# A change to a kernel

A Trainium2 kernel in raw Bass. Each change is traced through the code before it is run; then its result is given, and at the end why.

## The inputs

From the reference program:

~~~python
kernel_name = 'mk_seq_postln_d2_jaxref_r8_0cbe8a'
~~~

The reference program's inputs, by name, type and shape:

~~~text
L0_attn_x: float32 [8, 256, 128]
L0_attn_key_w: float32 [128, 128]
L0_attn_key_b: float32 [128]
L0_attn_vq_w: float32 [256, 128]
L0_attn_out_w: float32 [128, 128]
L0_attn_out_b: float32 [128]
L0_ffn_W: float32 [8, 128, 128]
L0_ffn_b: float32 [8, 128]
L0_ffn_logits: float32 [8]
L0_ffn_u: float32 [8]
L1_attn_projection_1nck: float32 [1, 16, 128, 8]
L1_attn_halves: float32 [16, 28]
L1_attn_diagonals_nk: float32 [16, 8]
L1_attn_mixer_w: float32 [128, 128]
L1_attn_mixer_b: float32 [128]
L1_ffn_w1_w: float32 [512, 128]
L1_ffn_w1_s: float32 [512]
L1_ffn_w2_w: float32 [512, 128]
L1_ffn_w2_s: float32 [512]
L1_ffn_h1_w: float32 [512, 512]
L1_ffn_h1_s: float32 [512]
L1_ffn_h2_w: float32 [512, 512]
L1_ffn_h2_s: float32 [512]
L1_ffn_w3_w: float32 [128, 512]
L1_ffn_w3_s: float32 [128]
~~~

## The kernel

This version passes the check below. Parts that the changes do not touch are left out, as marked.

~~~python
from contextlib import ExitStack
import concourse.bass as bass
from concourse import mybir
F32 = mybir.dt.float32
F32R = mybir.dt.float32r
I32 = mybir.dt.int32
ALU = mybir.AluOpType
ACT = mybir.ActivationFunctionType
AX_X = mybir.AxisListType.X
P = 128
SEQS, SEQ = 8, 256
GS = 2
T = GS * SEQ
NT = T // P
NG = SEQS // GS
TPS = SEQ // P
HEADS, HD = 16, 8
OPS = 8
HID = 512
NH = HID // P
EPS = 1e-5
STATES = 4
CREDIT = 1
PJ, RP, B4, B5, C6, C7, LOW = 4, HD, 5, 4, 2 * NH + 1, 2 * NH + 1, 2 * NH
def nth(group, per_group, k):
    return group * per_group + k
PACKS = (
# ... lines 28 to 36 left out
def first(group):
    return isinstance(group, int) and group == 0
MLP_PACKS = ("mlp", "hidden1", "hidden2")
MLP_COLUMNS = {"mlp": 2 * HID + NH * P, "hidden1": NH * HID, "hidden2": NH * HID}
def build(nc, x_tok, x_chan, packs, out):
    with ExitStack() as ctx:
        def sb(name, shape, dt=F32):
            return ctx.enter_context(nc.sbuf_tensor(name, shape, dt))
        def bank(name):
            return ctx.enter_context(nc.psum_tensor(name, [P, T], F32))
        def sem(name):
            return ctx.enter_context(nc.semaphore(name))
        pack_sb, view = {}, {}
        for pack, parts in PACKS:
            pack_sb[pack] = sb(pack + "_pack", [P, sum(n for _, n in parts)])
            at = 0
            for name, n in parts:
                view[name] = pack_sb[pack][:, at:at + n]
                at += n
        def cut(name, n):
            return view[name].rearrange("p (k c) -> p k c", k=n)
        key_w_sb, value_w_sb, query_w_sb, key_b_sb = view["key_w"], view["value_w"], view["query_w"], view["key_b"]
        rep_sb, blocks_sb, ident_sb = cut("rep", HD), view["blocks"], view["ident"]
        out_w_sb, out_w_rep_sb, out_b_sb = view["out_w"], cut("out_w_rep", HD), view["out_b"]
# ... lines 61 to 73 left out
        rep_r = sb("rep_r", [P, HD, P], F32R)
        s1_sb, s2_sb, h1s_sb, h2s_sb, s3_sb = view["s1"], view["s2"], view["h1s"], view["h2s"], view["s3"]
        power = sb("power", [P, NT])
        route = sb("route", [P, 16, OPS])
        chosen_w, chosen_b = sb("chosen_w", [P, P]), sb("chosen_b", [P, P])
        proj_metric = sb("proj_metric", [P, P])
        xT, xt = sb("xT", [P, T]), sb("xt", [P, T])
        res0 = sb("res0", [P, T])
        keep = sb("keep", [P, T])
        query = sb("query", [P, T])
        value = sb("value", [P, GS, SEQ + 1])
        dvalue = sb("dvalue", [P, T])
        dvalue_parts = [sb(f"dvalue_{which}", [P, T], F32R) for which in ("high", "low")]
        state = sb("state", [P, STATES, T])
        read = sb("read", [P, HD, T])
        direct = sb("direct", [P, T])
        total = [sb(f"total{n}", [P, T]) for n in range(4)]
        stats = [sb(f"stats{n}", [P, NT, 6]) for n in range(4)]
        moments = [sb(f"moments{n}", [P, NT, 2]) for n in range(4)]
        varied = [sb(f"varied{n}", [P, NT]) for n in range(4)]
        rstd = [sb(f"rstd{n}", [P, NT]) for n in range(4)]
        normed = [sb(f"normed{n}", [P, T]) for n in range(4)]
        x1T, x2T = sb("x1T", [P, T]), sb("x2T", [P, T])
        x3T_parts = [sb(f"x3T_{which}", [P, T], F32R) for which in ("high", "low")]
        res1, res2, res3 = sb("res1", [P, T]), sb("res2", [P, T]), sb("res3", [P, T])
        heads, moved = sb("heads", [P, T]), sb("moved", [P, T])
# ... lines 100 to 103 left out
        hid_parts = [even, odd, even]
        narrowed = gate[:, 0, :]
        rep_bank = [bank("rep_bank0"), bank("rep_bank1")]
        y1_bank, pj_bank = bank("y1_bank"), bank("pj_bank")
        b4_bank, b5_bank = bank("b4_bank"), bank("b5_bank")
        c_bank = [bank("c6_bank"), bank("c7_bank")]
        loaded = {pack: sem(pack + "_loaded") for pack, _ in PACKS}
        xT_loaded, xt_loaded, stored = sem("xT_loaded"), sem("xt_loaded"), sem("stored")
        const_ready, route_step, chosen_ready, pm_ready, pm_copied = (
            sem("const_ready"), sem("route_step"), sem("chosen_ready"), sem("pm_ready"), sem("pm_copied"))
        pj_ready, pj_free = sem("pj_ready"), sem("pj_free")
        dv_ready, rep_ready, scan_done, read_ready, y1_ready = (
            sem("dv_ready"), sem("rep_ready"), sem("scan_done"), sem("read_ready"), sem("y1_ready"))
        b_ready, b4_free, b5_free = sem("b_ready"), sem("b4_free"), sem("b5_free")
# ... lines 118 to 122 left out
        dv_step, rep_cast = sem("dv_step"), sem("rep_cast")
        res_ready = [sem(f"res{n}_ready") for n in range(4)]
# ... lines 125 to 129 left out
        ln_out = [sem(f"ln{n}_out") for n in range(4)]
        def tile(j):
            return slice(j * P, (j + 1) * P)
        def steps(step, eng):
            step(0, None, None)
            step(1, 0, None)
            with eng.Fori(0, NG - 2) as c:
                step(c + 2, c + 1, c)
            step(None, NG - 1, NG - 2)
            step(None, None, NG - 1)
        block = ctx.enter_context(nc.Block())
        @block.sync
        def _(sp):
            def load_pack(pack):
                sp.dma_start(pack_sb[pack][:], packs[pack]).then_inc(loaded[pack], 16)
            load_pack("project")
            def load(a):
                sp.dma_start(xT[:], x_chan[:, bass.ts(a, T)]).then_inc(xT_loaded, 16)
                sp.dma_start(xt[:].rearrange("p (j c) -> p j c", j=NT),
                             x_tok[bass.ts(a, NT), :, :].rearrange("j p c -> p j c")).then_inc(xt_loaded, 16)
            def step(a, b, c):
                if a is not None:
                    if not first(a):
                        sp.wait_ge(pj_ready, nth(a, PJ, -1))
                        sp.wait_ge(res_ready[0], a)
                    load(a)
                    if first(a):
                        for pack, _ in PACKS[1:]:
                            load_pack(pack)
                if c is not None:
                    sp.wait_ge(ln_out[3], nth(c, 1, 1))
                    sp.dma_start(out[bass.ts(c, NT), :, :].rearrange("j p c -> p j c"),
                                 normed[3][:].rearrange("p (j c) -> p j c", j=NT)).then_inc(stored, 16)
            steps(step, sp)
            sp.wait_ge(stored, 16 * NG)
        @block.gpsimd
        def _(pool):
            nc.gpsimd.memset(value[:], 0.0).then_inc(const_ready, 1)
            nc.gpsimd.memset(power[:], -0.5).then_inc(const_ready, 1)
            nc.gpsimd.memset(ones[:], 1.0).then_inc(const_ready, 1)
            pool.wait_ge(const_ready, 3)
            def residual(n, group, out_, in_, bias):
                view = "p (j c) -> p j c"
                nc.gpsimd.tensor_tensor(out_[:].rearrange(view, j=NT), in_[:].rearrange(view, j=NT),
                                        bias[:].unsqueeze(1).to_broadcast([P, NT, P]), ALU.add).then_inc(res_ready[n], 1)
            def inverse_std(n, group):
                pool.wait_ge(ln_varied[n], nth(group, 1, 1))
                nc.gpsimd.tensor_tensor(rstd[n][:], varied[n][:], power[:], ALU.pow).then_inc(ln_rstd[n], 1)
            def cut_weights():
                for i, pack in enumerate(MLP_PACKS):
                    pool.wait_ge(high_ready, i + 1)
                    nc.gpsimd.tensor_tensor(part[pack][1][:], pack_sb[pack][:], part[pack][0][:].bitcast(F32),
                                            ALU.subtract).then_inc(low_cut, 1)
            def low_part(c, layer, m):
                k = (layer - 1) * NH + m
                per = (C6, C7)[m % 2]
                pool.wait_ge(c_free[m % 2], nth(c, per, NH + k // 2 + 1) + CREDIT)
                nc.gpsimd.tensor_tensor(hid_parts[layer][1][:, m, :], hid[:, m, :],
                                        hid_parts[layer][0][:, m, :].bitcast(F32), ALU.subtract).then_inc(low_ready, 1)
            def step(a, b, c):
                if b is not None:
                    pool.wait_ge(ln_out[0], nth(b, 1, 1))
                    if first(b):
                        pool.wait_ge(chosen_ready, 2)
                    residual(1, b, res1, normed[0], chosen_b)
                if a is not None:
                    pool.wait_ge(xt_loaded, nth(a, 16, 16))
                    if first(a):
                        pool.wait_ge(loaded["attend"], 16)
                    residual(0, a, res0, xt, out_b_sb)
                if b is not None:
                    inverse_std(1, b)
                    pool.wait_ge(ln_out[1], nth(b, 1, 1))
                    if first(b):
                        pool.wait_ge(loaded["metric"], 16)
                    residual(2, b, res2, normed[1], mixer_b_sb)
                if c is not None:
                    for m in range(NH):
                        low_part(c, 1, m)
                    low_part(c, 2, 0)
                if a is not None:
                    if first(a):
                        cut_weights()
                    inverse_std(0, a)
                if b is not None:
                    inverse_std(2, b)
                if c is not None:
                    for m in range(1, NH):
                        low_part(c, 2, m)
                    inverse_std(3, c)
            steps(step, pool)
        @block.scalar
        def _(act):
            def routing():
                act.wait_ge(loaded["routed"], 16)
                act.wait_ge(route_step, 1)
                nc.scalar.activation(route[:, 1, :], route[:, 0, :], ACT.Exp, accum_out=route[:, 2, 0:1]).then_inc(route_step, 1)
                nc.scalar.activation(route[:, 3, :], noise_sb[:], ACT.Ln).then_inc(route_step, 1)
                act.wait_ge(route_step, 3)
                nc.scalar.activation(route[:, 4, 0:1], route[:, 2, 0:1], ACT.Ln).then_inc(route_step, 1)
                nc.scalar.activation(route[:, 5, :], route[:, 3, :], ACT.Ln, scale=-1.0).then_inc(route_step, 1)
                act.wait_ge(pm_ready, 1)
                nc.scalar.copy(proj_metric[:], b5_bank[:, 0:P]).then_inc(pm_copied, 1)
            def projection(a, k, out_, func, bias=0.0):
                act.wait_ge(pj_ready, nth(a, PJ, k))
                nc.scalar.activation(out_, pj_bank[:] if k != 2 else pj_bank[:].rearrange("p (s t) -> p s t", s=GS),
                                     func, bias=bias).then_inc(pj_free, 1)
            def move(b, k, out_, bank_, free, n=T):
                act.wait_ge(b_ready, nth(b, B4 + B5, k))
                nc.scalar.copy(out_, bank_[:, 0:n]).then_inc(free, 1)
            def silu(c, m):
                act.wait_ge(c_ready[0], nth(c, C6, m + 1))
                nc.scalar.activation(gate[:, m, :], c_bank[0][:], ACT.Silu, scale=s1_sb[:, m:m + 1]).then_inc(c_free[0], 1)
            def split_weights():
                for pack in MLP_PACKS:
                    act.wait_ge(loaded[pack], 16)
                    nc.scalar.copy(part[pack][0][:], pack_sb[pack][:]).then_inc(high_ready, 1)
                for i, pack in enumerate(MLP_PACKS):
                    act.wait_ge(low_cut, i + 1)
                    nc.scalar.activation(pack_sb[pack][:], part[pack][1][:].bitcast(F32), ACT.Abs,
                                         accum_out=low_sums[:, i:i + 1]).then_inc(low_summed, 1)
            def gelu(c, layer, m):
                per = (C6, C7)[m % 2]
                act.wait_ge(c_ready[m % 2], nth(c, per, NH + (layer - 1) * NH // 2 + m // 2 + 1))
                scale = (h1s_sb, h2s_sb)[layer - 1][:, m:m + 1]
                nc.scalar.activation(hid[:, m, :], c_bank[m % 2][:], ACT.Gelu, scale=scale)
                nc.scalar.activation(hid_parts[layer][0][:, m, :], c_bank[m % 2][:], ACT.Gelu,
                                     scale=scale).then_inc(c_free[m % 2], 1)
            def step(a, b, c):
                if b is not None:
                    move(b, 1, x1T[:], b4_bank, b4_free)
                if c is not None:
                    act.wait_ge(ln_out[2], nth(c, 1, 1))
                    act.wait_ge(c_free[1], nth(c, C7, 0) + CREDIT)
                    nc.scalar.copy(res3[:], normed[2][:]).then_inc(res_ready[3], 1)
                if a is not None:
                    if first(a):
                        act.wait_ge(loaded["project"], 16)
                        act.wait_ge(loaded["scales"], 16)
                        act.wait_ge(const_ready, 3)
                    else:
                        act.wait_ge(scan_done, nth(a, RP, 0))
                    projection(a, 1, keep[:], ACT.Sigmoid, bias=key_b_sb[:, 0:1])
                    projection(a, 2, value[:, :, 1:SEQ + 1], ACT.Copy)
                    if first(a):
                        act.wait_ge(loaded["attend"], 16)
                        nc.scalar.copy(rep_r[:], rep_sb[:]).then_inc(rep_cast, 1)
                if c is not None:
                    silu(c, 0)
                    silu(c, 1)
                if a is not None:
                    if not first(a):
                        act.wait_ge(read_ready, nth(a, RP, 0))
                    projection(a, 3, query[:], ACT.Copy)
                    if first(a):
                        routing()
                        split_weights()
                if c is not None:
                    silu(c, 2)
                    silu(c, 3)
                    gelu(c, 1, 0)
                if b is not None:
                    move(b, 3, x2T[:], b4_bank, b4_free)
                if c is not None:
                    gelu(c, 1, 1)
                if b is not None:
                    move(b, 4, heads[:], b5_bank, b5_free)
                    move(b, 5, moved[:], b4_bank, b4_free)
                if c is not None:
                    gelu(c, 1, 2)
                    gelu(c, 1, 3)
                if b is not None:
                    move(b, 7, mixed[:].rearrange("p s c -> p (s c)"), b4_bank, b4_free, GS * P)
                if c is not None:
                    for m in range(NH):
                        gelu(c, 2, m)
                if b is not None:
                    move(b, 9, x3T_parts[0][:], b4_bank, x3_high)
                if c is not None:
                    act.wait_ge(c_ready[0], nth(c, C6, C6))
                    nc.scalar.activation(narrowed[:], c_bank[0][:], ACT.Copy, scale=s3_sb[:, 0:1]).then_inc(c_free[0], 1)
            steps(step, act)
        @block.vector
        def _(dve):
            def routing():
                v = nc.vector
                done = [0]
                def link(ins, to):
                    ins.then_inc(route_step, 1)
                    dve.wait_ge(route_step, to)
                dve.wait_ge(loaded["routed"], 16)
                v.reduce_max(route[:, 6, 0:1], logits_sb[:], AX_X).then_inc(chosen_ready, 1)
                dve.wait_ge(chosen_ready, 1)
                v.tensor_scalar(route[:, 0, :], logits_sb[:], route[:, 6, 0:1], None, ALU.subtract).then_inc(route_step, 1)
                dve.wait_ge(route_step, 5)
                link(v.tensor_scalar(route[:, 7, :], route[:, 0, :], route[:, 4, 0:1], None, ALU.subtract), 6)
                link(v.tensor_tensor(route[:, 8, :], route[:, 7, :], route[:, 5, :], ALU.subtract), 7)
                link(v.reduce_max(route[:, 9, 0:1], route[:, 8, :], AX_X), 8)
                link(v.tensor_scalar(route[:, 10, :], route[:, 8, :], route[:, 9, 0:1], None, ALU.is_equal), 9)
                link(v.tensor_tensor(route[:, 11, :], route[:, 10, :], rank_sb[:], ALU.mult), 10)
                link(v.reduce_max(route[:, 12, 0:1], route[:, 11, :], AX_X), 11)
                link(v.tensor_scalar(route[:, 13, :], route[:, 11, :], route[:, 12, 0:1], None, ALU.is_equal), 12)
                at = 12
                for o in range(OPS):
                    for dst, src in ((chosen_w, ffn_w_sb), (chosen_b, ffn_b_sb)):
                        hot = route[:, 13, o:o + 1]
                        if o == 0:
                            ins = v.tensor_scalar(dst[:], src[:, o, :], hot, None, ALU.mult)
                        else:
                            ins = v.scalar_tensor_tensor(dst[:], src[:, o, :], hot, dst[:], ALU.mult, ALU.add)
                        ins.then_inc(route_step, 1)
                        at += 1
                    dve.wait_ge(route_step, at)
                v.memset(route[:, 14, :], 0.0).then_inc(chosen_ready, 1)
            def low_parts_flag():
                dve.wait_ge(flag_ready, 1)
                nc.vector.reduce_max(route[:, 15, 0:1], b5_bank[:, P:P + len(MLP_PACKS)], AX_X).then_inc(flag_ready, 1)
                dve.wait_ge(flag_ready, 2)
                nc.vector.tensor_scalar(low_flag[:], route[:, 15, 0:1], 0.0, None, ALU.is_gt).then_inc(flag_ready, 1)
            def norm_stats(n, group, ready, value_, bank_, free):
                dve.wait_ge(ready, value_)
                dve.wait_ge(res_ready[n], nth(group, 1, 1))
                ins = nc.vector.tensor_tensor(total[n][:], bank_[:], (res0, res1, res2, res3)[n][:], ALU.add)
                ins.then_inc(ln_sum[n], 1)
                dve.wait_ge(ln_sum[n], nth(group, 1, 1))
                norm_moments(n, group)
            def norm_moments(n, group):
                for j in range(NT):
                    ins = nc.vector.bn_stats(stats[n][:, j, :], total[n][:, tile(j)])
                ins.then_inc(ln_stats[n], 1)
                dve.wait_ge(const_ready, 3)
                dve.wait_ge(ln_stats[n], nth(group, 1, 1))
                for j in range(NT):
                    ins = nc.vector.bn_aggr(moments[n][:, j, :], stats[n][:, j, :])
                ins.then_inc(ln_moments[n], 1)
                dve.wait_ge(ln_moments[n], nth(group, 1, 1))
                nc.vector.tensor_scalar(varied[n][:], moments[n][:, :, 1], EPS, None, ALU.add).then_inc(ln_varied[n], 1)
            def norm_out(n, group):
                dve.wait_ge(ln_rstd[n], nth(group, 1, 1))
                if n == 2 and not first(group):
                    dve.wait_ge(res_ready[3], group)
                for j in range(NT):
                    ins = nc.vector.tensor_scalar(normed[n][:, tile(j)], total[n][:, tile(j)], moments[n][:, j, 0:1],
                                                  rstd[n][:, j:j + 1], ALU.subtract, ALU.mult)
                ins.then_inc(ln_out[n], 1)
            def scan(a, e):
                dve.wait_ge(rep_ready, nth(a, RP, e + 1))
                if e == 0:
                    dve.wait_ge(pj_free, nth(a, PJ, 1))
                if not first(a) or e >= STATES:
                    dve.wait_ge(read_ready, nth(a, RP, e + 1 - STATES))
                for s in range(GS):
                    at = slice(s * SEQ, (s + 1) * SEQ)
                    ins = nc.vector.tensor_tensor_scan(state[:, e % STATES, at], rep_bank[e % 2][:, at], keep[:, at], 0.0,
                                                       ALU.add, ALU.mult)
                ins.then_inc(scan_done, 1)
            def read_state(a, e):
                dve.wait_ge(scan_done, nth(a, RP, e + 1))
                if e == 0:
                    dve.wait_ge(pj_free, nth(a, PJ, 3))
                nc.vector.tensor_tensor(read[:, e, :], state[:, e % STATES, :], query[:], ALU.mult).then_inc(read_ready, 1)
            def product(c, m):
                dve.wait_ge(c_ready[1], nth(c, C7, m + 1))
                dve.wait_ge(c_free[0], nth(c, C6, m + 1) + CREDIT)
                nc.vector.scalar_tensor_tensor(hid[:, m, :], c_bank[1][:], s2_sb[:, m:m + 1], gate[:, m, :],
                                               ALU.mult, ALU.mult).then_inc(c_free[1], 1)
            def product_parts(c, half):
                at = slice(half * NH // 2, (half + 1) * NH // 2)
                dve.wait_ge(c_free[1], nth(c, C7, (half + 1) * NH // 2) + CREDIT)
                nc.vector.tensor_copy(hid_parts[0][0][:, at, :], hid[:, at, :]).then_inc(parts_step, 1)
                dve.wait_ge(parts_step, nth(c, 2, half + 1))
                nc.vector.tensor_tensor(hid_parts[0][1][:, at, :], hid[:, at, :],
                                        hid_parts[0][0][:, at, :].bitcast(F32), ALU.subtract).then_inc(hid0_ready, 1)
            def step(a, b, c):
                if c is not None:
                    product(c, 0)
                if a is not None:
                    if first(a):
                        dve.wait_ge(const_ready, 3)
                    dve.wait_ge(pj_free, nth(a, PJ, 2))
                    nc.vector.tensor_tensor(dvalue[:].rearrange("p (s t) -> p s t", s=GS), value[:, :, 0:SEQ],
                                            value[:, :, 1:SEQ + 1], ALU.subtract).then_inc(dv_step, 1)
                    dve.wait_ge(dv_step, nth(a, 2, 1))
                    nc.vector.tensor_copy(dvalue_parts[0][:], dvalue[:]).then_inc(dv_step, 1)
                    dve.wait_ge(dv_step, nth(a, 2, 2))
                    nc.vector.tensor_tensor(dvalue_parts[1][:], dvalue[:], dvalue_parts[0][:].bitcast(F32),
                                            ALU.subtract).then_inc(dv_ready, 1)
                if c is not None:
                    product(c, 1)
# ... lines 419 to 423 left out
                    product(c, 3)
                    product_parts(c, 1)
                if a is not None:
                    dve.wait_ge(pj_ready, nth(a, PJ, 4))
                    nc.vector.tensor_tensor(direct[:].rearrange("p (s t) -> p s t", s=GS),
                                            pj_bank[:].rearrange("p (s t) -> p s t", s=GS),
                                            value[:, :, 1:SEQ + 1], ALU.mult).then_inc(pj_free, 1)
                    scan(a, 0)
                    scan(a, 1)
                    read_state(a, 0)
# ... lines 434 to 447 left out
                        read_state(a, e - 1)
                    read_state(a, HD - 1)
                if first(a):
                    routing()
                if b is not None:
                    norm_stats(2, b, b_ready, nth(b, B4 + B5, 8), b5_bank, b5_free)
                if a is not None:
# ... lines 455 to 465 left out
                if c is not None:
# ... lines 467 to 471 left out
                    if not first(c):
                        dve.wait_ge(stored, 16 * c)
                    norm_out(3, c)
            steps(step, dve)
        @block.tensor
        def _(pe):
            def proj_step(a, k, w, src):
                if not first(a) or k > 1:
                    pe.wait_ge(pj_free, nth(a, PJ, k - 1))
                nc.tensor.matmul(pj_bank[:], w[:], src[:], start=True, stop=True).then_inc(pj_ready, 1)
            def replicate(a, e):
                if e == 0:
                    pe.wait_ge(dv_ready, nth(a, 1, 1))
                if not first(a) or e >= 2:
                    pe.wait_ge(scan_done, nth(a, RP, e - 1))
                nc.tensor.matmul(rep_bank[e % 2][:], rep_r[:, e, :], dvalue_parts[0][:], start=True, stop=False)
                nc.tensor.matmul(rep_bank[e % 2][:], rep_r[:, e, :], dvalue_parts[1][:], start=False,
                                 stop=True).then_inc(rep_ready, 1)
            def attend(a, e):
                pe.wait_ge(read_ready, nth(a, RP, e + 1))
                if e == 0 and not first(a):
                    pe.wait_ge(ln_sum[0], a)
                for j in range(NT):
                    nc.tensor.matmul(y1_bank[:, tile(j)], read[:, e, tile(j)], out_w_rep_sb[:, e, :],
                                     start=(e == 0 and j == 0), stop=False, skip_group_check=True)
            def attend_direct(a):
                pe.wait_ge(pj_free, nth(a, PJ, 4))
                for j in range(NT):
                    ins = nc.tensor.matmul(y1_bank[:, tile(j)], direct[:, tile(j)], out_w_sb[:],
                                           start=False, stop=(j == NT - 1), skip_group_check=True)
                ins.then_inc(y1_ready, 1)
            def transposes(b, n):
                pe.wait_ge(ln_out[n], nth(b, 1, 1))
                for j in range(NT):
                    ins = nc.tensor.transpose(b4_bank[:, tile(j)], normed[n][:, tile(j)], ident_sb[:])
                ins.then_inc(b_ready, 1)
            def per_tile(bank_, src, w):
                for j in range(NT):
                    ins = nc.tensor.matmul(bank_[:, tile(j)], src[:, tile(j)], w(j), start=True, stop=True)
                return ins
# ... lines 512 to 522 left out
            def swiglu(c, m):
                for i, w in ((0, w1_parts), (1, w2_parts)):
                    pe.wait_ge(c_free[i], nth(c, (C6, C7)[i], m) + CREDIT)
                    by_parts(c_bank[i], [[w[n][:, tile(m)]] for n in range(2)],
                             [[x3T_parts[n][:]] for n in range(2)]).then_inc(c_ready[i], 1)
            def hidden(c, layer, m):
                at = NH + (layer - 1) * NH // 2
                if m == 0:
                    if layer == 1:
                        pe.wait_ge(hid0_ready, nth(c, 2, 2))
                    else:
                        pe.wait_ge(low_ready, nth(c, LOW, NH))
                pe.wait_ge(c_free[m % 2], nth(c, (C6, C7)[m % 2], at + m // 2) + CREDIT)
                by_parts(c_bank[m % 2], [[w[:, k, tile(m)] for k in range(NH)] for w in h_parts[layer - 1]],
                         [[x[:, k, :] for k in range(NH)] for x in hid_parts[layer - 1]]).then_inc(c_ready[m % 2], 1)
            def narrow(c):
                pe.wait_ge(low_ready, nth(c, LOW, LOW))
                by_parts(c_bank[0], [[w[:, k, :] for k in range(NH)] for w in w3_parts],
                         [[x[:, k, :] for k in range(NH)] for x in hid_parts[2]]).then_inc(c_ready[0], 1)
            def turn_back(c):
                pe.wait_ge(c_free[0], nth(c, C6, C6) + CREDIT)
                for j in range(NT):
                    ins = nc.tensor.transpose(c_bank[1][:, tile(j)], narrowed[:, tile(j)], ident_sb[:])
                ins.then_inc(c_ready[1], 1)
            def step(a, b, c):
                if a is not None:
                    if first(a):
                        pe.wait_ge(loaded["project"], 16)
                    pe.wait_ge(xT_loaded, nth(a, 16, 16))
                    proj_step(a, 1, key_w_sb, xT)
                if b is not None:
                    if not first(b):
                        pe.wait_ge(b4_free, nth(b, B4, 0))
                    transposes(b, 0)
                if a is not None:
                    proj_step(a, 2, value_w_sb, xT)
                if c is not None:
                    pe.wait_ge(b4_free, nth(c, B4, B4))
                    swiglu(c, 0)
                if b is not None:
                    if not first(b):
                        pe.wait_ge(ln_sum[2], nth(b, 1, 0))
                    pe.wait_ge(b4_free, nth(b, B4, 1))
                    per_tile(b5_bank, x1T, lambda j: chosen_w[:]).then_inc(b_ready, 1)
                if c is not None:
                    swiglu(c, 1)
                if a is not None:
                    proj_step(a, 3, query_w_sb, xT)
                if c is not None:
                    swiglu(c, 2)
                if a is not None:
                    proj_step(a, 4, blocks_sb, query)
                    if first(a):
                        pe.wait_ge(loaded["attend"], 16)
                        pe.wait_ge(rep_cast, 1)
                    replicate(a, 0)
                    replicate(a, 1)
                if c is not None:
                    swiglu(c, 3)
                    hidden(c, 1, 0)
                if a is not None:
                    replicate(a, 2)
                    attend(a, 0)
                if b is not None:
                    transposes(b, 1)
                if c is not None:
                    hidden(c, 1, 1)
                if b is not None:
                    pe.wait_ge(b4_free, nth(b, B4, 2))
                    per_tile(b5_bank, x2T, lambda j: proj_sb[:]).then_inc(b_ready, 1)
                    nc.tensor.matmul(b4_bank[:], proj_metric[:], x2T[:], start=True, stop=True).then_inc(b_ready, 1)
                if a is not None:
                    replicate(a, 3)
                    attend(a, 1)
                if c is not None:
                    hidden(c, 1, 2)
                if a is not None:
                    replicate(a, 4)
                    attend(a, 2)
                if b is not None:
                    pe.wait_ge(b5_free, nth(b, B5 - 2, 1))
                    for s in range(GS):
                        for j in range(TPS):
# ... lines 606 to 611 left out
                if a is not None:
                    replicate(a, 5)
                    attend(a, 3)
                if b is not None:
                    pe.wait_ge(b4_free, nth(b, B4, 3))
                    pe.wait_ge(b5_free, nth(b, B5 - 2, 2))
                    for s in range(GS):
                        ins = nc.tensor.matmul(b4_bank[:, tile(s)], gram[:, s, :], mixer_w_sb[:], start=True, stop=True)
                    ins.then_inc(b_ready, 1)
                if a is not None:
                    replicate(a, 6)
                    attend(a, 4)
                if c is not None:
                    hidden(c, 2, 0)
                if b is not None:
                    pe.wait_ge(b4_free, nth(b, B4, 4))
                    per_tile(b5_bank, moved, lambda j: mixed[:, j // TPS, :]).then_inc(b_ready, 1)
                if a is not None:
# ... lines 630 to 636 left out
                    attend_direct(a)
                if first(a):
                    pe.wait_ge(loaded["metric"], 16)
                    nc.tensor.matmul(b5_bank[:, 0:P], proj_t_sb[:], metric_sb[:], start=True,
                                     stop=True).then_inc(pm_ready, 1)
                    pe.wait_ge(pm_copied, 1)
                    pe.wait_ge(chosen_ready, 2)
                    pe.wait_ge(low_summed, len(MLP_PACKS))
                    nc.tensor.matmul(b5_bank[:, P:P + len(MLP_PACKS)], ones[:], low_sums[:, 0:len(MLP_PACKS)],
                                     start=True, stop=True).then_inc(flag_ready, 1)
                    pe.wait_ge(flag_ready, 3)
                    has_low.append(nc.tensor.value_load(low_flag[0:1, 0:1], min_val=0, max_val=1))
# ... lines 649 to 660 left out
def kernel(L0_attn_x, L0_attn_key_w, L0_attn_key_b, L0_attn_vq_w, L0_attn_out_w, L0_attn_out_b, L0_ffn_W, L0_ffn_b,
# ... lines 662 to 667 left out
    def rows(v):
        return np.broadcast_to(np.asarray(v).reshape(1, -1), (P, np.asarray(v).size))
    def per_chunk(v):
        return np.asarray(v).reshape(NH, P).T
    def contracted(w):
        return np.asarray(w).T.reshape(NH, P, -1).transpose(1, 0, 2)
# ... lines 674 to 682 left out
    metric = np.zeros((HEADS, HD, HEADS, HD), np.float32)
    upper, lower = np.triu_indices(HD, k=1)
    for h in range(HEADS):
        metric[h, upper, h, lower] = np.asarray(L1_attn_halves)[h]
        metric[h, lower, h, upper] = np.asarray(L1_attn_halves)[h]
        metric[h, np.arange(HD), h, np.arange(HD)] = np.asarray(L1_attn_diagonals_nk)[h]
    proj = np.asarray(L1_attn_projection_1nck)[0].transpose(1, 0, 2).reshape(P, P)
    parts = {
        "key_w": np.asarray(L0_attn_key_w).T,
        "key_b": np.asarray(L0_attn_key_b).reshape(P, 1),
        "value_w": vq[:P].T,
        "query_w": vq[P:].T,
        "out_w": out_t,
# ... lines 696 to 722 left out
    for pack, names in PACKS:
# ... lines 724 to 726 left out
    ins = {name: nc.dram_tensor(name, a.shape, mybir.dt.from_np(a.dtype), kind="ExternalInput").ap()
           for name, a in arrays.items()}
    out = nc.dram_tensor("out", arrays["x_tok"].shape, F32, kind="ExternalOutput").ap()
# ... lines 730 to 733 left out
~~~

## The check

Each version is built for the chip and then run in the instruction-level simulator with its race detector on. The run must end, and the outputs must be finite and agree with the reference within bounds. A version can fail by a data race, a semaphore race, a deadlock, NaN or inf, wrong values, a read of memory that it has not written, or a refusal by the build. The simulator fills memory that was never written with NaN and refuses most reads of bytes that still belong to an earlier tile.

## Change 1, to the kernel above

~~~diff
--- before.py
+++ after.py
@@ -20,8 +20,10 @@
 NH = HID // P
 EPS = 1e-5
 STATES = 4
+READS = 4
 CREDIT = 1
-PJ, RP, B4, B5, C6, C7, LOW = 4, HD, 5, 4, 2 * NH + 1, 2 * NH + 1, 2 * NH
+RP, B4, B5, C6, C7, LOW = HD, 5, 4, 2 * NH + 1, 2 * NH + 1, 2 * NH
+PROJECTIONS = 3
 def nth(group, per_group, k):
     return group * per_group + k
 PACKS = (
@@ -46,9 +48,12 @@
             return ctx.enter_context(nc.psum_tensor(name, [P, T], F32))
         def sem(name):
             return ctx.enter_context(nc.semaphore(name))
+        shared = [sb(f"shared{n}", [P, NH * HID + 3 * OPS]) for n in range(2)]
         pack_sb, view = {}, {}
         for pack, parts in PACKS:
-            pack_sb[pack] = sb(pack + "_pack", [P, sum(n for _, n in parts)])
+            n = sum(n for _, n in parts)
+            pack_sb[pack] = (shared[0][:, 0:n] if pack in ("routed", "hidden1") else
+                             shared[1][:, 0:n] if pack == "hidden2" else sb(pack + "_pack", [P, n])[:])
             at = 0
             for name, n in parts:
                 view[name] = pack_sb[pack][:, at:at + n]
@@ -77,15 +82,15 @@
         route = sb("route", [P, 16, OPS])
         chosen_w, chosen_b = sb("chosen_w", [P, P]), sb("chosen_b", [P, P])
         proj_metric = sb("proj_metric", [P, P])
-        xT, xt = sb("xT", [P, T]), sb("xt", [P, T])
+        xT, xt = shared[1], sb("xt", [P, T])
         res0 = sb("res0", [P, T])
-        keep = sb("keep", [P, T])
-        query = sb("query", [P, T])
-        value = sb("value", [P, GS, SEQ + 1])
+        keep = sb("keep", [P, NG * T])
+        query = sb("query", [P, NG * T])
+        value = sb("value", [P, SEQS, SEQ + 1])
         dvalue = sb("dvalue", [P, T])
         dvalue_parts = [sb(f"dvalue_{which}", [P, T], F32R) for which in ("high", "low")]
         state = sb("state", [P, STATES, T])
-        read = sb("read", [P, HD, T])
+        read = sb("read", [P, READS, T])
         direct = sb("direct", [P, T])
         total = [sb(f"total{n}", [P, T]) for n in range(4)]
         stats = [sb(f"stats{n}", [P, NT, 6]) for n in range(4)]
@@ -93,7 +98,8 @@
         varied = [sb(f"varied{n}", [P, NT]) for n in range(4)]
         rstd = [sb(f"rstd{n}", [P, NT]) for n in range(4)]
         normed = [sb(f"normed{n}", [P, T]) for n in range(4)]
-        x1T, x2T = sb("x1T", [P, T]), sb("x2T", [P, T])
+        x1T = sb("x1T", [P, T])
+        x2T = x1T
         x3T_parts = [sb(f"x3T_{which}", [P, T], F32R) for which in ("high", "low")]
         res1, res2, res3 = sb("res1", [P, T]), sb("res2", [P, T]), sb("res3", [P, T])
         heads, moved = sb("heads", [P, T]), sb("moved", [P, T])
@@ -104,14 +110,17 @@
         hid_parts = [even, odd, even]
         narrowed = gate[:, 0, :]
         rep_bank = [bank("rep_bank0"), bank("rep_bank1")]
-        y1_bank, pj_bank = bank("y1_bank"), bank("pj_bank")
+        y1_bank = bank("y1_bank")
         b4_bank, b5_bank = bank("b4_bank"), bank("b5_bank")
+        proj_bank = [bank("proj_bank"), b4_bank]
         c_bank = [bank("c6_bank"), bank("c7_bank")]
         loaded = {pack: sem(pack + "_loaded") for pack, _ in PACKS}
-        xT_loaded, xt_loaded, stored = sem("xT_loaded"), sem("xt_loaded"), sem("stored")
+        xT_loaded = [sem(f"xT{g}_loaded") for g in range(NG)]
+        xt_loaded, stored = sem("xt_loaded"), sem("stored")
         const_ready, route_step, chosen_ready, pm_ready, pm_copied = (
             sem("const_ready"), sem("route_step"), sem("chosen_ready"), sem("pm_ready"), sem("pm_copied"))
-        pj_ready, pj_free = sem("pj_ready"), sem("pj_free")
+        proj_ready, proj_out = sem("proj_ready"), sem("proj_out")
+        sum_ready, direct_ready, attended = sem("sum_ready"), sem("direct_ready"), sem("attended")
         dv_ready, rep_ready, scan_done, read_ready, y1_ready = (
             sem("dv_ready"), sem("rep_ready"), sem("scan_done"), sem("read_ready"), sem("y1_ready"))
         b_ready, b4_free, b5_free = sem("b_ready"), sem("b4_free"), sem("b5_free")
@@ -142,25 +151,29 @@
         def _(sp):
             def load_pack(pack):
                 sp.dma_start(pack_sb[pack][:], packs[pack]).then_inc(loaded[pack], 16)
+            def load_tokens(g):
+                sp.dma_start(xt[:].rearrange("p (j c) -> p j c", j=NT),
+                             x_tok[bass.ts(g, NT), :, :].rearrange("j p c -> p j c")).then_inc(xt_loaded, 16)
             load_pack("project")
-            def load(a):
-                sp.dma_start(xT[:], x_chan[:, bass.ts(a, T)]).then_inc(xT_loaded, 16)
-                sp.dma_start(xt[:].rearrange("p (j c) -> p j c", j=NT),
-                             x_tok[bass.ts(a, NT), :, :].rearrange("j p c -> p j c")).then_inc(xt_loaded, 16)
-            def step(a, b, c):
-                if a is not None:
-                    if not first(a):
-                        sp.wait_ge(pj_ready, nth(a, PJ, -1))
-                        sp.wait_ge(res_ready[0], a)
-                    load(a)
-                    if first(a):
-                        for pack, _ in PACKS[1:]:
-                            load_pack(pack)
-                if c is not None:
-                    sp.wait_ge(ln_out[3], nth(c, 1, 1))
-                    sp.dma_start(out[bass.ts(c, NT), :, :].rearrange("j p c -> p j c"),
-                                 normed[3][:].rearrange("p (j c) -> p j c", j=NT)).then_inc(stored, 16)
-            steps(step, sp)
+            for g in range(NG):
+                at = slice(g * T, (g + 1) * T)
+                sp.dma_start(xT[:, at], x_chan[:, at]).then_inc(xT_loaded[g], 16)
+                if g == 0:
+                    load_pack("attend")
+            load_tokens(0)
+            for pack in ("routed", "scales", "metric", "mlp"):
+                load_pack(pack)
+            sp.wait_ge(proj_ready, PROJECTIONS * NG)
+            load_pack("hidden2")
+            sp.wait_ge(chosen_ready, 2)
+            load_pack("hidden1")
+            with sp.Fori(1, NG) as g:
+                sp.wait_ge(res_ready[0], g)
+                load_tokens(g)
+            with sp.Fori(0, NG) as g:
+                sp.wait_ge(ln_out[3], nth(g, 1, 1))
+                sp.dma_start(out[bass.ts(g, NT), :, :].rearrange("j p c -> p j c"),
+                             normed[3][:].rearrange("p (j c) -> p j c", j=NT)).then_inc(stored, 16)
             sp.wait_ge(stored, 16 * NG)
         @block.gpsimd
         def _(pool):
@@ -230,10 +243,22 @@
                 nc.scalar.activation(route[:, 5, :], route[:, 3, :], ACT.Ln, scale=-1.0).then_inc(route_step, 1)
                 act.wait_ge(pm_ready, 1)
                 nc.scalar.copy(proj_metric[:], b5_bank[:, 0:P]).then_inc(pm_copied, 1)
-            def projection(a, k, out_, func, bias=0.0):
-                act.wait_ge(pj_ready, nth(a, PJ, k))
-                nc.scalar.activation(out_, pj_bank[:] if k != 2 else pj_bank[:].rearrange("p (s t) -> p s t", s=GS),
-                                     func, bias=bias).then_inc(pj_free, 1)
+            def projections():
+                for n in range(PROJECTIONS * NG):
+                    g, k = divmod(n, PROJECTIONS)
+                    bank_ = proj_bank[n % 2]
+                    act.wait_ge(proj_ready, n + 1)
+                    if k == 0:
+                        ins = nc.scalar.activation(keep[:, g * T:(g + 1) * T], bank_[:], ACT.Sigmoid, bias=key_b_sb)
+                    elif k == 1:
+                        ins = nc.scalar.copy(value[:, g * GS:(g + 1) * GS, 1:SEQ + 1],
+                                             bank_[:].rearrange("p (s t) -> p s t", s=GS))
+                    else:
+                        ins = nc.scalar.copy(query[:, g * T:(g + 1) * T], bank_[:])
+                    ins.then_inc(proj_out, 1)
+                    if n == 1:
+                        act.wait_ge(loaded["attend"], 16)
+                        nc.scalar.copy(rep_r[:], rep_sb).then_inc(rep_cast, 1)
             def move(b, k, out_, bank_, free, n=T):
                 act.wait_ge(b_ready, nth(b, B4 + B5, k))
                 nc.scalar.copy(out_, bank_[:, 0:n]).then_inc(free, 1)
@@ -262,28 +287,16 @@
                     act.wait_ge(ln_out[2], nth(c, 1, 1))
                     act.wait_ge(c_free[1], nth(c, C7, 0) + CREDIT)
                     nc.scalar.copy(res3[:], normed[2][:]).then_inc(res_ready[3], 1)
-                if a is not None:
-                    if first(a):
-                        act.wait_ge(loaded["project"], 16)
-                        act.wait_ge(loaded["scales"], 16)
-                        act.wait_ge(const_ready, 3)
-                    else:
-                        act.wait_ge(scan_done, nth(a, RP, 0))
-                    projection(a, 1, keep[:], ACT.Sigmoid, bias=key_b_sb[:, 0:1])
-                    projection(a, 2, value[:, :, 1:SEQ + 1], ACT.Copy)
-                    if first(a):
-                        act.wait_ge(loaded["attend"], 16)
-                        nc.scalar.copy(rep_r[:], rep_sb[:]).then_inc(rep_cast, 1)
+                if first(a):
+                    act.wait_ge(loaded["project"], 16)
+                    act.wait_ge(const_ready, 3)
+                    projections()
+                    routing()
+                    act.wait_ge(loaded["scales"], 16)
+                    split_weights()
                 if c is not None:
                     silu(c, 0)
                     silu(c, 1)
-                if a is not None:
-                    if not first(a):
-                        act.wait_ge(read_ready, nth(a, RP, 0))
-                    projection(a, 3, query[:], ACT.Copy)
-                    if first(a):
-                        routing()
-                        split_weights()
                 if c is not None:
                     silu(c, 2)
                     silu(c, 3)
@@ -374,20 +387,19 @@
                 ins.then_inc(ln_out[n], 1)
             def scan(a, e):
                 dve.wait_ge(rep_ready, nth(a, RP, e + 1))
-                if e == 0:
-                    dve.wait_ge(pj_free, nth(a, PJ, 1))
                 if not first(a) or e >= STATES:
                     dve.wait_ge(read_ready, nth(a, RP, e + 1 - STATES))
                 for s in range(GS):
                     at = slice(s * SEQ, (s + 1) * SEQ)
-                    ins = nc.vector.tensor_tensor_scan(state[:, e % STATES, at], rep_bank[e % 2][:, at], keep[:, at], 0.0,
-                                                       ALU.add, ALU.mult)
+                    ins = nc.vector.tensor_tensor_scan(state[:, e % STATES, at], rep_bank[e % 2][:, at],
+                                                       keep[:, bass.ds(a * T + s * SEQ, SEQ)], 0.0, ALU.add, ALU.mult)
                 ins.then_inc(scan_done, 1)
             def read_state(a, e):
                 dve.wait_ge(scan_done, nth(a, RP, e + 1))
-                if e == 0:
-                    dve.wait_ge(pj_free, nth(a, PJ, 3))
-                nc.vector.tensor_tensor(read[:, e, :], state[:, e % STATES, :], query[:], ALU.mult).then_inc(read_ready, 1)
+                if not first(a) or e >= READS:
+                    dve.wait_ge(attended, nth(a, RP, e + 1 - READS))
+                nc.vector.tensor_tensor(read[:, e % READS, :], state[:, e % STATES, :], query[:, bass.ts(a, T)],
+                                        ALU.mult).then_inc(read_ready, 1)
             def product(c, m):
                 dve.wait_ge(c_ready[1], nth(c, C7, m + 1))
                 dve.wait_ge(c_free[0], nth(c, C6, m + 1) + CREDIT)
@@ -406,9 +418,10 @@
                 if a is not None:
                     if first(a):
                         dve.wait_ge(const_ready, 3)
-                    dve.wait_ge(pj_free, nth(a, PJ, 2))
-                    nc.vector.tensor_tensor(dvalue[:].rearrange("p (s t) -> p s t", s=GS), value[:, :, 0:SEQ],
-                                            value[:, :, 1:SEQ + 1], ALU.subtract).then_inc(dv_step, 1)
+                        dve.wait_ge(proj_out, 2)
+                    seqs = bass.ts(a, GS)
+                    nc.vector.tensor_tensor(dvalue[:].rearrange("p (s t) -> p s t", s=GS), value[:, seqs, 0:SEQ],
+                                            value[:, seqs, 1:SEQ + 1], ALU.subtract).then_inc(dv_step, 1)
                     dve.wait_ge(dv_step, nth(a, 2, 1))
                     nc.vector.tensor_copy(dvalue_parts[0][:], dvalue[:]).then_inc(dv_step, 1)
                     dve.wait_ge(dv_step, nth(a, 2, 2))
@@ -424,10 +437,12 @@
                     product(c, 3)
                     product_parts(c, 1)
                 if a is not None:
-                    dve.wait_ge(pj_ready, nth(a, PJ, 4))
+                    dve.wait_ge(sum_ready, nth(a, 1, 1))
+                    if first(a):
+                        dve.wait_ge(proj_out, 3)
                     nc.vector.tensor_tensor(direct[:].rearrange("p (s t) -> p s t", s=GS),
-                                            pj_bank[:].rearrange("p (s t) -> p s t", s=GS),
-                                            value[:, :, 1:SEQ + 1], ALU.mult).then_inc(pj_free, 1)
+                                            proj_bank[0][:].rearrange("p (s t) -> p s t", s=GS),
+                                            value[:, bass.ts(a, GS), 1:SEQ + 1], ALU.mult).then_inc(direct_ready, 1)
                     scan(a, 0)
                     scan(a, 1)
                     read_state(a, 0)
@@ -448,6 +463,7 @@
                         read_state(a, e - 1)
                     read_state(a, HD - 1)
                 if first(a):
+                    dve.wait_ge(proj_out, PROJECTIONS * NG)
                     routing()
                 if b is not None:
                     norm_stats(2, b, b_ready, nth(b, B4 + B5, 8), b5_bank, b5_free)
@@ -475,10 +491,22 @@
             steps(step, dve)
         @block.tensor
         def _(pe):
-            def proj_step(a, k, w, src):
-                if not first(a) or k > 1:
-                    pe.wait_ge(pj_free, nth(a, PJ, k - 1))
-                nc.tensor.matmul(pj_bank[:], w[:], src[:], start=True, stop=True).then_inc(pj_ready, 1)
+            def project(n):
+                g, k = divmod(n, PROJECTIONS)
+                if k == 0:
+                    pe.wait_ge(xT_loaded[g], 16)
+                if n >= 2:
+                    pe.wait_ge(proj_out, n - 1)
+                if n == 4:
+                    pe.wait_ge(direct_ready, 1)
+                nc.tensor.matmul(proj_bank[n % 2][:], (key_w_sb, value_w_sb, query_w_sb)[k],
+                                 xT[:, g * T:(g + 1) * T], start=True, stop=True).then_inc(proj_ready, 1)
+            def sum_query(a):
+                pe.wait_ge(proj_out, 3 if first(a) else PROJECTIONS * NG)
+                if not first(a):
+                    pe.wait_ge(direct_ready, a)
+                nc.tensor.matmul(proj_bank[0][:], blocks_sb, query[:, bass.ts(a, T)], start=True,
+                                 stop=True).then_inc(sum_ready, 1)
             def replicate(a, e):
                 if e == 0:
                     pe.wait_ge(dv_ready, nth(a, 1, 1))
@@ -492,10 +520,11 @@
                 if e == 0 and not first(a):
                     pe.wait_ge(ln_sum[0], a)
                 for j in range(NT):
-                    nc.tensor.matmul(y1_bank[:, tile(j)], read[:, e, tile(j)], out_w_rep_sb[:, e, :],
-                                     start=(e == 0 and j == 0), stop=False, skip_group_check=True)
+                    ins = nc.tensor.matmul(y1_bank[:, tile(j)], read[:, e % READS, tile(j)], out_w_rep_sb[:, e, :],
+                                           start=(e == 0 and j == 0), stop=False, skip_group_check=True)
+                ins.then_inc(attended, 1)
             def attend_direct(a):
-                pe.wait_ge(pj_free, nth(a, PJ, 4))
+                pe.wait_ge(direct_ready, nth(a, 1, 1))
                 for j in range(NT):
                     ins = nc.tensor.matmul(y1_bank[:, tile(j)], direct[:, tile(j)], out_w_sb[:],
                                            start=False, stop=(j == NT - 1), skip_group_check=True)
@@ -545,17 +574,14 @@
                     ins = nc.tensor.transpose(c_bank[1][:, tile(j)], narrowed[:, tile(j)], ident_sb[:])
                 ins.then_inc(c_ready[1], 1)
             def step(a, b, c):
-                if a is not None:
-                    if first(a):
-                        pe.wait_ge(loaded["project"], 16)
-                    pe.wait_ge(xT_loaded, nth(a, 16, 16))
-                    proj_step(a, 1, key_w_sb, xT)
+                if first(a):
+                    pe.wait_ge(loaded["project"], 16)
+                    for n in range(PROJECTIONS):
+                        project(n)
                 if b is not None:
                     if not first(b):
                         pe.wait_ge(b4_free, nth(b, B4, 0))
                     transposes(b, 0)
-                if a is not None:
-                    proj_step(a, 2, value_w_sb, xT)
                 if c is not None:
                     pe.wait_ge(b4_free, nth(c, B4, B4))
                     swiglu(c, 0)
@@ -566,12 +592,10 @@
                     per_tile(b5_bank, x1T, lambda j: chosen_w[:]).then_inc(b_ready, 1)
                 if c is not None:
                     swiglu(c, 1)
-                if a is not None:
-                    proj_step(a, 3, query_w_sb, xT)
                 if c is not None:
                     swiglu(c, 2)
                 if a is not None:
-                    proj_step(a, 4, blocks_sb, query)
+                    sum_query(a)
                     if first(a):
                         pe.wait_ge(loaded["attend"], 16)
                         pe.wait_ge(rep_cast, 1)
@@ -581,6 +605,9 @@
                     swiglu(c, 3)
                     hidden(c, 1, 0)
                 if a is not None:
+                    if first(a):
+                        project(3)
+                        project(4)
                     replicate(a, 2)
                     attend(a, 0)
                 if b is not None:
@@ -594,11 +621,17 @@
                 if a is not None:
                     replicate(a, 3)
                     attend(a, 1)
+                    if first(a):
+                        project(5)
+                        project(6)
                 if c is not None:
                     hidden(c, 1, 2)
                 if a is not None:
                     replicate(a, 4)
                     attend(a, 2)
+                    if first(a):
+                        project(7)
+                        project(8)
                 if b is not None:
                     pe.wait_ge(b5_free, nth(b, B5 - 2, 1))
                     for s in range(GS):
@@ -612,6 +645,9 @@
                 if a is not None:
                     replicate(a, 5)
                     attend(a, 3)
+                    if first(a):
+                        project(9)
+                        project(10)
                 if b is not None:
                     pe.wait_ge(b4_free, nth(b, B4, 3))
                     pe.wait_ge(b5_free, nth(b, B5 - 2, 2))
@@ -621,6 +657,8 @@
                 if a is not None:
                     replicate(a, 6)
                     attend(a, 4)
+                    if first(a):
+                        project(11)
                 if c is not None:
                     hidden(c, 2, 0)
                 if b is not None:
@@ -637,6 +675,7 @@
                     attend_direct(a)
                 if first(a):
                     pe.wait_ge(loaded["metric"], 16)
+                    pe.wait_ge(proj_out, PROJECTIONS * NG)
                     nc.tensor.matmul(b5_bank[:, 0:P], proj_t_sb[:], metric_sb[:], start=True,
                                      stop=True).then_inc(pm_ready, 1)
                     pe.wait_ge(pm_copied, 1)
~~~

### Trace

1. The diff, in order.
   - Constants: `READS = 4`, `PROJECTIONS = 3`; `PJ` goes.
   - `shared[0]` holds packs "routed" and "hidden1"; `shared[1]` holds `xT` and "hidden2". Other packs become `[:]` views.
   - `keep`, `query` and `value` grow to all four groups; `read` shrinks to 4 slots; `x2T = x1T`.
   - `pj_bank` becomes `proj_bank = [new bank, b4_bank]`.
   - Semaphores `xT_loaded[g]`, `proj_ready`, `proj_out`, `sum_ready`, `direct_ready`, `attended` replace `pj_ready`, `pj_free`.
   - SP: one prologue and two loops. ACT: `projections()`, with routing and weight splitting moved to the start of step 0.
   - DVE: indexed reads, new waits. PE: `project(n)`, `sum_query(a)`, increment on `attend`, projections spread over step 0.

2. Sizes. `shared` has 4*512+24 = 2072 columns. Hidden packs need 2048, `xT` needs 4*512 = 2048. The split of "routed" is in the omitted lines; its visible uses (three 8-wide views, two of 8*128) sum to 2072. Growth in bytes per partition: keep 6144, query 6144, value 6168, total 18456. Savings: packs and xT 26720-16576 = 10144, read 8192, x2T 2048, total 20384. The sum shrinks. PSUM: rep 2, y1, proj, b4, b5, c 2 = 8 banks, unchanged.

3. Is a projection bank overwritten before it is read? Writer: `pe.wait_ge(proj_out, n - 1)` for n >= 2. n=2 waits 1 (output 0 taken), n=3 waits 2, n=11 waits 10, which covers output 9. Bank 0 also takes `sum_query(0)` between n=2 and n=4. That waits `proj_out` 3, so output 2 has been taken; n=4 waits `direct_ready` 1, so DVE has read the sum. For a=1 `sum_query` waits `proj_out` 12 and `direct_ready` 1; for a=3 it waits `direct_ready` 3. Closed.

4. Does b4 as the odd bank meet the transposes? `transposes(0, 0)` runs in step 1 with no `b4_free` wait. PE passes `pe.wait_ge(proj_out, PROJECTIONS * NG)` in step 0 before the metric matmul, so ACT has read n=11. `b4_free` is not incremented by projections, so its counts hold.

5. Can step 0 lock up? PE runs n=0..2 and then `sum_query(0)`, which needs `proj_out` 3. ACT reaches n=2 after `loaded["attend"]`, queued second among the loads. DVE's `direct` needs `sum_ready` 1, then scans. n=4 needs `direct_ready` 1, which DVE issues before its first scan, and that scan needs only `replicate(0)`, already issued. Apart from the replicates and attends that stand before them in PE order, the later projections need only ACT, which waits for nothing but `proj_ready`. All 12 finish.

6. The new loads: ACT's `split_weights` waits for "hidden1", which SP issues after `chosen_ready` 2. Does anything needed for `chosen_ready` sit behind the splitting? DVE's routing needs `proj_out` 12 and ACT's four `route_step` increments; ACT's `routing()` precedes `split_weights()`. ACT also needs `pm_ready`, which PE issues before its wait on `low_summed`. Pool waits in `cut_weights` before `inverse_std(0, 0)`; the group-0 norm needs y1, hence all eight reads, and it comes after `routing()` in DVE order. `hidden2` is issued before that, on `proj_ready` 12. No cycle.

7. Are the old bytes dead when the shared loads land? `hidden2` overwrites xT after `proj_ready` 12. PE waited on each `xT_loaded[g]`, and the Trainium skill's TensorE page says matmuls complete in program order, so all twelve reads are done. `hidden1` overwrites "routed" after `chosen_ready` 2, whose last increment follows `dve.wait_ge(route_step, at)` over every chosen-weight instruction; ACT's noise read is in the first five steps. Closed.

8. SP now issues all token loads before any store. `load_tokens(3)` needs `res_ready[0]` 3, from `residual(0, 2)` in step (2,1,0), which needs no store. Store 0 follows; `norm_out(3, 1)` in step (3,2,1) needs `stored` 16. Closed. Each token load waits for the preceding residual, itself behind the preceding load, so `xt_loaded` never has two in flight. Stores are separated by `norm_out`'s wait on `stored`.

9. The read ring: `read_state(a, e)` waits `attended` 8a+e-3. For a=0, e=4 it is 1, freeing slot 0; e=7 waits 4. For a=1, e=0 it is 5, meaning attend(0,4), the last user of slot 0. For a=3, e=7 it is 28, attend(3,3). By the time scan(e) has run, PE has issued replicate(e), and attend(e-3) stands before it in PE order for the printed e. The lines with replicate(7) and the late attends are partly left out; their names are unchanged. The ring closes, with eight increments per group.

10. Removed waits. DVE's `pj_free` wait guarded, indirectly, the rewriting of `dvalue_parts` while `replicate(a-1, 7)` might read. `scan(a-1, 7)` waits `rep_ready` 8a, after that matmul, and precedes the rewrite on DVE. `direct` is rewritten after `sum_ready` a+1, which PE issues after `attend_direct(a-1)`. ACT's waits on `scan_done` and `read_ready` guarded keep, value and query, now written once per group.

11. First reads. DVE waits `const_ready` 3 and `proj_out` 2 for keep and value, `proj_out` 3 for query; groups 1 to 3 are covered by `proj_out` 12 before `routing()`. ACT waits for "project" before the bias and `const_ready` 3 before overwriting the memset. If `blocks` lies in "attend", `proj_out` 3 follows ACT's wait on it. "scales" is waited for before any silu.

12. `x2T = x1T`: `move(b, 3)` waits `b_ready` 9b+3, raised after the matmul at 9b+2 that reads x1T. `move(b+1, 1)` waits 9b+10, after both x2T readers at 9b+4 and 9b+5. Closed.

13. Operands: DVE reads one PSUM and one SBUF input in the scan and in `direct`, within the PSUM page's limit of one tensor input from PSUM. Dynamic slices such as `bass.ts(a, GS)` keep partitions in dim 0, and group 3 ends at column 2048 or sequence 8, in bounds.

14. No fault was followed to a failure. The riskiest access is the load of "hidden1" over "routed" with ACT blocked behind it; `sp.wait_ge(chosen_ready, 2)` closes the overlap, and ACT's order of `routing()` before `split_weights()` closes the cycle. Some doubt stays with lines left out. The forecast is a pass.

Verdict before the run: it passes the check (chance of passing: 84 in 100).

### Result

The version passed the check.

## Why change 1 passed

A near version failed with a semaphore race:

~~~text
SemaphoreRace: PE (I-1145) waits for semaphore $108 xT_loaded >= 16, which can be met by SP (I-53) (incremented it to 16) and also by SP (I-57) (incremented it to 64): on hardware the wait may pass after either.
~~~

From that version to this one:

~~~diff
--- before.py
+++ after.py
@@ -116,5 +116,6 @@
         c_bank = [bank("c6_bank"), bank("c7_bank")]
         loaded = {pack: sem(pack + "_loaded") for pack, _ in PACKS}
-        xT_loaded, xt_loaded, stored = sem("xT_loaded"), sem("xt_loaded"), sem("stored")
+        xT_loaded = [sem(f"xT{g}_loaded") for g in range(NG)]
+        xt_loaded, stored = sem("xt_loaded"), sem("stored")
         const_ready, route_step, chosen_ready, pm_ready, pm_copied = (
             sem("const_ready"), sem("route_step"), sem("chosen_ready"), sem("pm_ready"), sem("pm_copied"))
@@ -157,5 +158,5 @@
             for g in range(NG):
                 at = slice(g * T, (g + 1) * T)
-                sp.dma_start(xT[:, at], x_chan[:, at]).then_inc(xT_loaded, 16)
+                sp.dma_start(xT[:, at], x_chan[:, at]).then_inc(xT_loaded[g], 16)
                 if g == 0:
                     load_pack("attend")
@@ -494,5 +495,5 @@
                 g, k = divmod(n, PROJECTIONS)
                 if k == 0:
-                    pe.wait_ge(xT_loaded, 16 * (g + 1))
+                    pe.wait_ge(xT_loaded[g], 16)
                 if n >= 2:
                     pe.wait_ge(proj_out, n - 1)
~~~

The easiest place to break is the new prologue: SP issues four `xT` loads with no wait among them, only the "attend" load in between. What keeps them apart is `xT_loaded = [sem(f"xT{g}_loaded") for g in range(NG)]` with `pe.wait_ge(xT_loaded[g], 16)`: each semaphore receives one DMA, so 16 means that group's bytes have landed.

The near version put all four on one semaphore and waited for `16 * (g + 1)`. The message shows PE's wait for 16 being met by SP (I-53), reaching 16, or SP (I-57), reaching 64; these are likely the first and fourth `xT` loads. The Trainium skill's DMA page gives the rule: a DMA's 16 increments come from up to 16 engines finishing independently, so a later load's early increments can fill an earlier load's count. The wait could pass before group 0 has landed. Message and page agree; a chip run of this kernel is not run.

The kernel before the change also used one `xT_loaded`, protected by `sp.wait_ge(pj_ready, nth(a, PJ, -1))`: each later load waited for matmuls that PE issued after its own `xT_loaded` wait. The change removes that wait. `xt_loaded` stays shared, but `sp.wait_ge(res_ready[0], g)` keeps one token load in flight.

The trace in hindsight. The forecast was right. Step 5 has one false detail: the "attend" load is third among SP's loads, after "project" and the first `xT` load, not second. Its "need only ACT" also leaves out PE's own waits on `xT_loaded[g]` at n=6 and n=9. Neither changes its conclusion. Steps 3, 5, 7 and 9 carried it: the bank reuse, the absence of a cycle in step 0, the shared buffers and the read ring, whose waits recount to 1, 4, 5 and 28.

The trace missed the point the near run exposes. Step 7 says PE "waited on each `xT_loaded[g]`" but does not ask why four loads in flight, each with its own wait, need four semaphores. Step 8 put that question to `xt_loaded` and `stored` only.

Step 2's "routed" split, step 6's place for the group-0 norm and step 9's late attends rested partly on left-out lines; the pass settles these for the simulator.

To carry over. When loads once separated by a consumer's wait are hoisted to be issued back to back, check that each DMA in flight has its own semaphore or that every wait on a shared one counts all the DMAs that can be in flight on it, since a shared count that covers only some of them does not say which load has landed.
